# A change to a kernel

A Trainium2 kernel in raw Bass. Each change is traced through the code before it is run; then its result is given, and at the end why.

## The inputs

From the reference program:

~~~python
kernel_name = 'mk_xattn_seq_d1_seqx_r8_172d52'
_drawn_inputs = setup_inputs
def setup_inputs(seed: int=0):
    np.random.seed(seed)
    _w = jnp.asarray
    def _rec_inputs():
        import jax
        import jax.numpy as jnp
        _rk = jax.random.key(seed)
        x = 7.22e-05 + 1 * jax.random.normal(jax.random.fold_in(_rk, 1), (8, 100, 128), jnp.float32)
        _lenS = 100 - jax.random.randint(jax.random.fold_in(_rk, 7), (8,), 0, max(1, 100 // 4) + 1, jnp.int32)
        _lenS2 = 1444 - jax.random.randint(jax.random.fold_in(_rk, 8), (8,), 0, max(1, 1444 // 4) + 1, jnp.int32)
        _ctx_1024P = jax.random.normal(jax.random.fold_in(_rk, 11), (8, 16, 128), jnp.float32)
        _ctx_1024c = jax.random.dirichlet(jax.random.fold_in(_rk, 511), 0.3 * jnp.ones((16,), jnp.float32), (8, 1444))
        _ctx_1024t = jnp.einsum('bsk,bkd->bsd', _ctx_1024c, _ctx_1024P)
        _ctx_1024t = _ctx_1024t * jax.lax.rsqrt(jnp.mean(jnp.square(_ctx_1024t)) + 1e-12) * 0.953939
        ctx_1024 = 4.13588e-05 + 0.999923 * (_ctx_1024t + 0.3 * jax.random.normal(jax.random.fold_in(_rk, 611), (8, 1444, 128), jnp.float32))
        return (x, ctx_1024)
    x, ctx_1024 = _rec_inputs()
    def _L0_xattn_setup():
        import jax, jax.numpy as jnp
        import numpy as np
        N_HEAD, M_DIM, K_DIM, V_DIM = (16, 128, 64, 64)
        LN_EPS = 1e-05
        key = jax.random.key(seed)
        ks = jax.random.split(key, 10)
        B, L = (4, 256)
        q = jax.random.normal(ks[0], (B, L, M_DIM), dtype=jnp.float32)
        k = jax.random.normal(ks[1], (B, L, M_DIM), dtype=jnp.float32)
        v = jax.random.normal(ks[2], (B, L, M_DIM), dtype=jnp.float32)
        s = 1.0 / np.sqrt(M_DIM)
        W_qs = jax.random.normal(ks[3], (M_DIM, N_HEAD * K_DIM), dtype=jnp.float32) * s
        W_ks = jax.random.normal(ks[4], (M_DIM, N_HEAD * K_DIM), dtype=jnp.float32) * s
        W_vs = jax.random.normal(ks[5], (M_DIM, N_HEAD * V_DIM), dtype=jnp.float32) * s
        fc_w = jax.random.normal(ks[6], (N_HEAD * V_DIM, M_DIM), dtype=jnp.float32) * (1.0 / np.sqrt(N_HEAD * V_DIM))
        fc_b = jnp.zeros((M_DIM,), dtype=jnp.float32)
        ln_g = jnp.ones((M_DIM,), dtype=jnp.float32)
        ln_b = jnp.zeros((M_DIM,), dtype=jnp.float32)
        return {'q': q, 'k': k, 'v': v, 'W_qs': W_qs, 'W_ks': W_ks, 'W_vs': W_vs, 'fc_w': fc_w, 'fc_b': fc_b, 'ln_g': ln_g, 'ln_b': ln_b}
    _L0_xattn_all = _L0_xattn_setup()
    _L0_xattn_in = {k: v for k, v in _L0_xattn_all.items() if k in ('W_qs', 'W_ks', 'W_vs', 'fc_w', 'fc_b', 'ln_g', 'ln_b')}
    del _L0_xattn_all
    return {'x': x, 'ctx_1024': ctx_1024, 'L0_xattn_W_qs': _L0_xattn_in['W_qs'], 'L0_xattn_W_ks': _L0_xattn_in['W_ks'], 'L0_xattn_W_vs': _L0_xattn_in['W_vs'], 'L0_xattn_fc_w': _L0_xattn_in['fc_w'], 'L0_xattn_fc_b': _L0_xattn_in['fc_b'], 'L0_xattn_ln_g': _L0_xattn_in['ln_g'], 'L0_xattn_ln_b': _L0_xattn_in['ln_b']}
def setup_inputs(seed=0):
    import zlib
    import numpy as np
    out = dict(_drawn_inputs(seed))
    spreads = {'L0_xattn_fc_b': (0.0, 0.1), 'L0_xattn_ln_g': (1.0, 0.2), 'L0_xattn_ln_b': (0.0, 0.1)}
    factors = {}
    for name, (base, spread) in spreads.items():
        noise = np.random.default_rng([zlib.crc32(name.encode()), seed]).standard_normal(out[name].shape)
        drawn = base * np.exp(spread * noise) if base else spread * noise
        out[name] = jnp.asarray(drawn.astype(out[name].dtype))
    for name, factor in factors.items():
        out[name] = (out[name] * factor).astype(out[name].dtype)
    return out
~~~

## The kernel

This version passes the check below. Parts that the changes do not touch are left out, as marked.

~~~python
from contextlib import ExitStack
import concourse.bass as bass
from concourse import mybir
F32 = mybir.dt.float32
F32R = mybir.dt.float32r
ALU = mybir.AluOpType
ACT = mybir.ActivationFunctionType
AX = mybir.AxisListType
P = 128
HEADS = 16
WARM_UP = 6
KD = 64
TEMPERATURE = float(KD) ** 0.5
LN_EPS = 1e-5
SLOTS = 12
CHUNKS = 3
CS = SLOTS // CHUNKS
QG = 4
RING = 5
TBANKS = 2
GROUPS = [range(0, 3), range(3, 6), range(6, 9), range(9, 13)]
NG = len(GROUPS)
PRODUCT_SLOTS = [4, 4, 4, 5, 3, 4, 4, 4, 4, 3, 3, 2, 4]
PROJ_STEP = 4
SIDE = {2: [("q", 0)], PROJ_STEP: [("proj", 0)], 5: [("ctxT", 0)], 6: [("q", 1)], 7: [("ctxT", 1)], 8: [("q", 2)],
        9: [("ctxT", 2)], 11: [("q", 3)]}
NEXT = ("q", "ctxT")
PREV = ("proj",)
def cross_attention(nc, x, ctx, w_q, w_k, w_v, fc_w, fc_b, ln_g, ln_b, out):
    B, Q, D = x.shape
    K = ctx.shape[1]
    V = fc_w.shape[1]
    ROWS = HEADS * Q
    TILES = -(-ROWS // P)
    PAIRS = HEADS * KD // P
    WHALF = HEADS * KD // 2
    FULL, REST = divmod(K, SLOTS)
    assert max(SIDE) < TILES - 1
    assert D == P and V == P and Q <= P and REST == CS and TILES == GROUPS[-1].stop
    def keys_on(c):
        return FULL + 1 if c == 0 else FULL
    WIDTH = [CS * keys_on(c) for c in range(CHUNKS)]
    START = [sum(WIDTH[:c]) for c in range(CHUNKS)]
    assert sum(WIDTH) == K and max(WIDTH) <= 512
    def rows(t):
        return min(P, ROWS - P * t)
    def group_of(t):
        return next(g for g in range(NG) if t in GROUPS[g])
    def group_rows(g):
        return sum(rows(t) for t in GROUPS[g])
    def ready_heads(g):
        return P * GROUPS[g].start // Q
    NC = CHUNKS * TILES
    QBLOCKS = HEADS // QG
    QB = QG * Q
    def q_block_of(t):
        return (P * t + rows(t) - 1) // QB
    def step_entries(t):
        return [("s", t + 1, c) for c in range(CHUNKS)] + [(kind, t, n) for kind, n in SIDE.get(t, [])]
# ... lines 60 to 63 left out
    LAST_PROJ, LAST_PRODUCT = ("s", TILES, 0), ("s", TILES, 1)
# ... lines 65 to 69 left out
    LATE = {(0, 0): ("q", 2), (0, 1): ("wvT", 0), (0, 2): ("wvT", 1), (1, 0): ("q", 3), (1, 1): ("M", 0),
            (1, 2): ("M", 1), (2, 0): ("M", 2), (2, 1): ("M", 3), (2, 2): ("xT", 1)}
    LATE_STEPS = GROUPS[0].stop
    BY_ACT = [("wkT", 0), ("A", 1), ("wkT", 1), ("A", 3), ("wvT", 0), ("M", 0), ("M", 3)]
# ... lines 74 to 91 left out
    assert all(sum(len(PRODUCT[t]) for t in group) == SLOTS for group in GROUPS)
    def filled(e):
        return plain.index(e) + 1
    with ExitStack() as stack:
        def sb(name, shape, dt=F32):
            return stack.enter_context(nc.sbuf_tensor(name, shape, dt))
        def sem(name):
            return stack.enter_context(nc.semaphore(name))
        ident = sb("ident", [P, P])
        zeros = sb("zeros", [P, P])
        one = sb("one", [P, 1, 1])
        ctx_in = sb("ctx_in", [P, SLOTS, P])
        ctx_hi = sb("ctx_hi", [P, SLOTS, P], F32R)
        ctx_lo = sb("ctx_lo", [P, SLOTS, P], F32R)
        ctxT_hi = sb("ctxT_hi", [P, 2, K], F32R)
        ctxT_lo = sb("ctxT_lo", [P, 2, K], F32R)
        q_hi = sb("q_hi", [P, TILES * P], F32R)
        q_lo = sb("q_lo", [P, TILES * P], F32R)
        weights = sb("weights", [P, 2, K])
        wt_hi = [sb(f"wt_hi{i}", [P, SLOTS, group_rows(2 + i)], F32R) for i in range(2)]
        wt_lo = [sb(f"wt_lo{i}", [P, SLOTS, group_rows(2 + i)], F32R) for i in range(2)]
        mx = sb("mx", [P, TILES, CHUNKS])
        neg_max = sb("neg_max", [P, TILES])
        row_sum = sb("row_sum", [P, TILES, CHUNKS])
        total = sb("total", [P, TILES])
        recip = sb("recip", [P, TILES])
        recip_rows = sb("recip_rows", [P, P * len(GROUPS[-1])])
        attended = sb("attended", [P, ROWS])
        A = sb("A", [P, HEADS, P])
        M = sb("M", [P, HEADS, P])
# ... lines 122 to 137 left out
        recip_line = nc.dram_tensor("recip_line", [NG, P * len(GROUPS[-1])], F32, kind="Internal").ap()
        ring = [stack.enter_context(nc.psum_tensor(f"ring{i}", [P, 512], F32)) for i in range(RING)]
        tbank = [stack.enter_context(nc.psum_tensor(f"tbank{i}", [P, CS, P], F32)) for i in range(TBANKS)]
        pv = stack.enter_context(nc.psum_tensor("pv", [P, 512], F32))
        banks = ring + [pv] + [bank[:, :, :].rearrange("p s r -> p (s r)") for bank in tbank]
        ident_zeroed, ident_ready = sem("ident_zeroed"), sem("ident_ready")
        filler_set = sem("filler_set")
        x_loaded, wv_loaded = sem("x_loaded"), sem("wv_loaded")
        wq_loaded = [sem(f"wq_loaded{i}") for i in range(2)]
        wk_loaded = [sem(f"wk_loaded{i}") for i in range(2)]
        fc_loaded, rows_loaded, ctx_loaded = sem("fc_loaded"), sem("rows_loaded"), sem("ctx_loaded")
        zeros_set = sem("zeros_set")
        start_filled = sem("start_filled")
        start_copied, start_copied_act = sem("start_copied"), sem("start_copied_act")
# ... lines 152 to 155 left out
        exp_done = sem("exp_done")
        wt_ready = sem("wt_ready")
        wt_hi_done = sem("wt_hi_done")
        wt_lo_done = sem("wt_lo_done")
# ... lines 160 to 173 left out
        def batches(eng, body):
            body(0, True, False)
            with eng.Fori(1, B - 1) as b:
                body(b, False, False)
            body(B - 1, False, True)
        def in_this_batch(kind, first, last):
            return not (first and kind in PREV) and not (last and kind in NEXT)
        def side_work(t, first, last):
            return [(kind, n) for kind, n in SIDE.get(t, []) if in_this_batch(kind, first, last)]
        def there(e, first, last):
            if e[0] == "s":
                return not (last and e[1] == TILES)
            return in_this_batch(e[0], first, last)
        def read_out(e, b):
            kind, t, n = e
            if kind == "s":
                return exp_done, b * NC + (CHUNKS * t + n + 1)
            if kind == "q":
                return q_lo_done, b * QBLOCKS + (QBLOCKS + n + 1)
            if kind == "ctxT":
                return ctxT_lo_done, b * CHUNKS + (CHUNKS + n + 1)
            return y_ready, b
        def copied(e):
            by_act = e in BY_ACT
            mine = [f for f in plain if (f in BY_ACT) == by_act]
            return (start_copied_act if by_act else start_copied), mine.index(e) + 1
        def start_read_out(e):
            if e[0] in ("s", "q", "ctxT"):
                n = CHUNKS * e[1] + e[2] if e[0] == "s" else e[1]
                return {"s": exp_done, "q": q_lo_done, "ctxT": ctxT_lo_done}[e[0]], n + 1
            return copied(e)
        def bank(e, first):
            return banks[first_bank[e] if first else bank_of[e]]
        def bank_free(e, b, first, last):
            if first:
                before = [f for f in first_order[:first_order.index(e)] if first_bank[f] == first_bank[e]]
                if not before:
                    return None
                f = before[-1]
                return start_read_out(f) if len(f) == 2 or f[0] == "s" else read_out(f, b)
            before = [f for f in order[:order.index(e)] if bank_of[f] == bank_of[e] and there(f, first, last)]
            if before:
                return read_out(before[-1], b)
            return read_out([f for f in order if bank_of[f] == bank_of[e]][-1], b - 1)
        def place(e):
            kind, n = e
            if kind in ("A", "M"):
                h = 8 * (n // 2) + n % 2
                heads = slice(h, h + 7, 2)
                return (A[:, heads, :], 1.0 / TEMPERATURE) if kind == "A" else (M[:, heads, :], 1.0)
            return (wkT if kind == "wkT" else wT)[:, 4 * n:4 * n + 4, :], 1.0
        block = stack.enter_context(nc.Block())
        def load_ctx(sp, b):
            sp.dma_start(ctx_in[0:FULL, :, :],
                         ctx[b, 0:SLOTS * FULL, :].rearrange("(p s) d -> p s d", s=SLOTS)).then_inc(ctx_loaded, 16)
            sp.dma_start(ctx_in[FULL:FULL + 1, 0:CS, :],
                         ctx[b, SLOTS * FULL:K, :].rearrange("(p s) d -> p s d", s=CS)).then_inc(ctx_loaded, 16)
        @block.sync
        def _(sp):
            sp.dma_start(w_in[:, 0:WHALF], w_q[:, 0:WHALF]).then_inc(wq_loaded[0], 16)
            sp.dma_start(x_in[:, :, :], x.rearrange("b q d -> q b d")).then_inc(x_loaded, 16)
            sp.dma_start(w_in[:, WHALF:], w_q[:, WHALF:]).then_inc(wq_loaded[1], 16)
            sp.dma_start(fc_in[:, :, :], fc_w.rearrange("(n p) d -> p n d", p=P)).then_inc(fc_loaded, 16)
            for n, row in enumerate((fc_b, ln_g, ln_b)):
                sp.dma_start(rows_in[:, n, :], row.rearrange("(a d) -> a d", a=1).broadcast_to([Q, P]))\
                  .then_inc(rows_loaded, 16)
            sp.wait_ge(start_filled, filled(("wqT", 1)))
            sp.dma_start(w_in[:, :], w_v).then_inc(wv_loaded, 16)
            def spread_reciprocals(b, g, first):
                n = len(GROUPS[g])
                sp.wait_ge(recip_ready, b * NG + g + 1)
                sp.dma_start(recip_line[g, 0:P * n].rearrange("(p t) -> p t", t=n),
                             recip[:, GROUPS[g].start:GROUPS[g].stop]).then_inc(recip_stored, 16)
                sp.wait_ge(recip_stored, b * 16 * NG + 16 * (g + 1))
                if not (first and g == 0):
                    sp.wait_ge(attended_done, b * NG + g)
                sp.dma_start(recip_rows[:, 0:P * n], recip_line[g:g + 1, 0:P * n].broadcast_to([P, P * n]))\
                  .then_inc(rows_spread, 16)
            def body(b, first, last):
                if not last:
                    sp.wait_ge(ctx_lo_done, b * CHUNKS + CHUNKS)
                    sp.wait_ge(ctxT_ready, b * CHUNKS + CHUNKS)
                    load_ctx(sp, b + 1)
                for g in range(NG):
                    spread_reciprocals(b, g, first)
            batches(sp, body)
            sp.wait_ge(result_ready, B - 1)
            sp.dma_start(out[0:B - 1].rearrange("b q d -> q b d"), z[:, 0:B - 1, :]).then_inc(stored, 16)
            sp.wait_ge(result_ready, B)
            sp.dma_start(out[B - 1], z[:, B - 1, :]).then_inc(stored, 16)
            sp.wait_ge(stored, 32)
        @block.gpsimd
        def _(pool):
            pool.memset(ident[:, :], 0.0).then_inc(ident_zeroed, 1)
            pool.wait_ge(ident_zeroed, 1)
            pool.affine_select(out=ident[:, :], in_=ident[:, :], compare_op=ALU.not_equal, fill=1.0, base=0,
                               pattern=[[-1, P]], channel_multiplier=1).then_inc(ident_ready, 1)
            pool.memset(one[:, :, :], 1.0).then_inc(filler_set, 1)
            for part in (q_hi, q_lo):
                pool.memset(part[:, ROWS:TILES * P].bitcast(F32), 0.0).then_inc(filler_set, 1)
            def body(b, first, last):
                if first:
                    pool.wait_ge(filler_set, 1)
                pool.wait_ge(ctx_loaded, b * 32 + 32)
                for c in range(CHUNKS):
                    part = (slice(0, keys_on(c)), slice(CS * c, CS * c + CS))
                    if not first:
                        pool.wait_ge(pv_done, b * NG * CHUNKS + (c + 1 - CHUNKS))
                    pool.tensor_tensor(ctx_hi[part], ctx_in[part],
                                       one[0:keys_on(c), :, :].broadcast_to([keys_on(c), CS, P]), ALU.mult)\
                        .then_inc(ctx_hi_done, 1)
                    pool.wait_ge(ctx_hi_done, b * CHUNKS + c + 1)
                    pool.tensor_tensor(ctx_lo[part], ctx_in[part], ctx_hi[part].bitcast(F32), ALU.subtract)\
                        .then_inc(ctx_lo_done, 1)
                if first:
                    pool.wait_ge(x_loaded, 16)
                    pool.wait_ge(rows_loaded, 48)
                    pool.tensor_tensor(x_res[:, :, :], x_in[:, :, :],
                                       rows_in[:, 0:1, :].broadcast_to([Q, B, P]), ALU.add).then_inc(x_res_ready, 1)
            batches(pool, body)
        @block.tensor
        def _(pe):
            def wait_for_bank(e, b, first, last):
                free = bank_free(e, b, first, last)
                if free:
                    pe.wait_ge(*free)
            def scores(dst, parity, t, c):
                lhs = slice(P * t, P * t + P)
                keys = slice(START[c], START[c] + WIDTH[c])
                o = dst[:, 0:WIDTH[c]]
                pe.matmul(o, q_hi[:, lhs], ctxT_hi[:, parity, keys], start=True, stop=False)
                pe.matmul(o, q_hi[:, lhs], ctxT_lo[:, parity, keys], start=False, stop=False)
                pe.matmul(o, q_lo[:, lhs], ctxT_hi[:, parity, keys], start=False, stop=True).then_inc(scores_ready, 1)
            def transpose_ctx(dst, c):
                n = keys_on(c)
                for i in range(CS):
                    last = pe.transpose(dst[:, n * i:n * i + n], ctx_in[0:n, CS * c + i, :], ident[0:n, 0:n])
                last.then_inc(ctxT_ready, 1)
            def project_queries(dst, b, n):
                for i in range(QG):
                    last = pe.matmul(dst[:, Q * i:Q * i + Q], A[:, QG * n + i, :], xT[:, bass.ds(b * Q, Q)],
                                     start=True, stop=True)
                last.then_inc(q_ready, 1)
            def transpose_w(dst, source, n):
                for i in range(4):
                    pair = 4 * n + i
                    last = pe.transpose(dst[:, P * i:P * i + P], source[:, P * pair:P * pair + P], ident[:, :])
                return last
            def merge(dst, right, n):
                for i in range(4):
                    h = 8 * (n // 2) + 2 * i + n % 2
                    half = slice(KD * (h % 2), KD * (h % 2) + KD)
                    last = pe.matmul(dst[:, P * i:P * i + P], wT[half, h // 2, :], right[half, h // 2, :],
                                     start=True, stop=True)
                return last
            def start(e):
                dst = banks[first_bank[e]]
                wait_for_bank(e, 0, True, False)
                kind, n = e[0], e[1]
                if kind == "xT":
                    pe.wait_ge(x_loaded, 16)
                    for i in range(B // 2):
                        done = pe.transpose(dst[:, Q * i:Q * i + Q], x_in[:, B // 2 * n + i, :], ident[0:Q, 0:Q])
                elif kind in ("wqT", "wkT", "wvT"):
                    if kind == "wvT":
                        pe.wait_ge(wv_loaded, 16)
                    else:
                        pe.wait_ge((wq_loaded if kind == "wqT" else wk_loaded)[n], 16)
                    done = transpose_w(dst, wk_in if kind == "wkT" else w_in, n)
                elif kind == "A":
                    pe.wait_ge(*copied(("wqT", n // 2)))
                    pe.wait_ge(*copied(("wkT", n // 2)))
                    done = merge(dst, wkT, n)
                elif kind == "M":
                    pe.wait_ge(fc_loaded, 16)
                    pe.wait_ge(*copied(("wvT", n // 2)))
                    done = merge(dst, fc_in, n)
                elif kind == "ctxT":
                    pe.wait_ge(ctx_loaded, 32)
                    transpose_ctx(dst, n)
                elif kind == "q":
                    pe.wait_ge(*copied(("xT", 0)))
                    pe.wait_ge(*copied(("A", 2 * (n // 2))))
                    pe.wait_ge(*copied(("A", 2 * (n // 2) + 1)))
                    project_queries(dst, 0, n)
                else:
                    pe.wait_ge(ctxT_lo_done, e[2] + 1)
                    pe.wait_ge(q_lo_done, 1)
                    pe.wait_ge(filler_set, 3)
                    scores(dst, 0, 0, e[2])
                if kind not in ("ctxT", "q", "s"):
                    done.then_inc(start_filled, 1)
            pe.wait_ge(zeros_set, 1)
            for _ in range(WARM_UP):
# ... lines 368 to 371 left out
            def body(b, first, last):
                def next_scores(t, c):
                    e = ("s", t + 1, c)
                    dst = bank(e, first)
                    ahead = t == TILES - 1
                    tile, at = (0, b + 1) if ahead else (t + 1, b)
                    if c == 0 and (tile == 0 or q_block_of(tile) > q_block_of(tile - 1)):
                        pe.wait_ge(q_lo_done, at * QBLOCKS + q_block_of(tile) + 1)
                    if ahead:
                        pe.wait_ge(ctxT_lo_done, at * CHUNKS + c + 1)
                    wait_for_bank(e, b, first, last)
                    scores(dst, at % 2, tile, c)
                def transpose_weights(t, c):
                    k = CHUNKS * t + c
                    n = keys_on(c)
                    dst = tbank[k % TBANKS]
                    pe.wait_ge(exp_done, b * NC + k + 1)
                    if first and k < TBANKS:
                        wait_for_bank(("t", t, c), b, first, last)
                    else:
                        pe.wait_ge(wt_lo_done, b * NC + (k - TBANKS + 1 if k >= TBANKS else -((NC - 1 - k) % TBANKS)))
                    for i in range(CS):
                        at = START[c] + n * i
                        r = rows(t) if i else P
                        done = pe.transpose(dst[0:n, i, 0:r], weights[0:r, t % 2, at:at + n], ident[0:r, 0:r])
                    done.then_inc(wt_ready, 1)
                def side(t, kind, n):
                    dst = bank((kind, t, n), first)
                    wait_for_bank((kind, t, n), b, first, last)
                    if kind == "q":
                        project_queries(dst, b + 1, n)
                    elif kind == "ctxT":
                        pe.wait_ge(ctx_loaded, b * 32 + 64)
                        transpose_ctx(dst, n)
                    else:
                        pe.wait_ge(attended_done, b * NG)
                        project_out(dst, 0, HEADS)
                def context_product(t, part=None):
                    g = group_of(t)
                    if first and g == 0:
                        return
                    slots = PRODUCT[t]
                    if part is not None:
                        slots = slots[len(slots) * part // CHUNKS:len(slots) * (part + 1) // CHUNKS]
                    for s in slots:
                        c = s // CS
                        if s % CS == 0:
                            if g == 1:
                                pe.wait_ge(ctx_lo_done, b * CHUNKS + c + 1)
                            pe.wait_ge(wt_lo_done, b * NC + CHUNKS * (GROUPS[g].start - 1) + c + 1)
                        if s == 0 and first and g == 1:
                            pe.wait_ge(*start_read_out([e for e in first_order if first_bank[e] == PV_BANK][-1]))
                        elif s == 0:
                            pe.wait_ge(attended_done, b * NG + g - 1)
                        product(g - 1 if g else NG - 1, s)
                for t in range(TILES):
                    ahead = not (last and t == TILES - 1)
                    for c in range(CHUNKS):
# ... lines 430 to 436 left out
                        transpose_weights(t, c)
                        if first and t < LATE_STEPS:
                            start(LATE[t, c])
                        if not ahead:
                            context_product(t, c)
                    for kind, n in side_work(t, first, last):
                        side(t, kind, n)
                    if ahead:
                        context_product(t)
            def product(g, s, pv=pv):
                n = keys_on(s // CS)
                w = group_rows(g)
                hi, lo = wt_hi[g % 2][0:n, s, 0:w], wt_lo[g % 2][0:n, s, 0:w]
                pe.matmul(pv[:, 0:w], ctx_hi[0:n, s, :], hi, start=(s == 0), stop=False)
                pe.matmul(pv[:, 0:w], ctx_lo[0:n, s, :], hi, start=False, stop=False)
                done = pe.matmul(pv[:, 0:w], ctx_hi[0:n, s, :], lo, start=False, stop=(s == SLOTS - 1))
                if s % CS == CS - 1:
                    done.then_inc(pv_done, 1)
            def project_out(dst, h0, h1):
                for h in range(h0, h1):
                    done = pe.matmul(dst[0:Q, 0:V], attended[:, Q * h:Q * h + Q], M[:, h, :],
                                     start=(h == 0), stop=(h == HEADS - 1))
                if h1 == HEADS:
                    done.then_inc(proj_ready, 1)
            batches(pe, body)
            for c in range(CHUNKS):
                if c == 0:
                    wait_for_bank(LAST_PRODUCT, B - 1, False, True)
                pe.wait_ge(wt_lo_done, B * NC - CHUNKS + c + 1)
                for s in range(CS * c, CS * c + CS):
                    product(NG - 1, s, bank(LAST_PRODUCT, False))
            pe.wait_ge(attended_done, B * NG - 1)
            project_out(bank(LAST_PROJ, False), ready_heads(2), ready_heads(3))
            pe.wait_ge(attended_done, B * NG)
            project_out(bank(LAST_PROJ, False), ready_heads(3), HEADS)
        @block.scalar
        def _(act):
            act.dma_start(wk_in[:, 0:WHALF], w_k[:, 0:WHALF]).then_inc(wk_loaded[0], 16)
            load_ctx(act, 0)
            act.dma_start(wk_in[:, WHALF:], w_k[:, WHALF:]).then_inc(wk_loaded[1], 16)
            def exp_chunk(src, b, t, c):
                act.activation(weights[:, t % 2, START[c]:START[c] + WIDTH[c]], src[:, 0:WIDTH[c]], ACT.Exp,
                               bias=neg_max[:, t:t + 1], accum_out=row_sum[:, t, c:c + 1]).then_inc(exp_done, 1)
            def q_high(src, b, n):
                act.wait_ge(q_ready, b * QBLOCKS + n + 1)
                act.activation(q_hi[:, QB * n:QB * n + QB], src[:, 0:QB], ACT.Copy).then_inc(q_hi_done, 1)
            def ctxT_high(src, b, c):
                act.wait_ge(ctxT_ready, b * CHUNKS + c + 1)
                act.activation(ctxT_hi[:, b % 2, START[c]:START[c] + WIDTH[c]], src[:, 0:WIDTH[c]], ACT.Copy)\
                   .then_inc(ctxT_hi_done, 1)
            def start(e):
                src = banks[first_bank[e]]
                if e[0] == "q":
                    q_high(src, 0, e[1])
                elif e[0] == "ctxT":
                    ctxT_high(src, 0, e[1])
                elif e[0] == "s":
                    if e[2] == 0:
                        act.wait_ge(max_ready, 1)
                    exp_chunk(src, 0, 0, e[2])
                elif e in BY_ACT:
                    act.wait_ge(start_filled, filled(e))
                    dst, scale = place(e)
                    act.activation(dst, src[:, :].rearrange("p (h d) -> p h d", h=4), ACT.Copy, scale=scale)\
                        .then_inc(start_copied_act, 1)
            for e in early:
                start(e)
            def sum_squares(count):
                act.wait_ge(mean_ready, count)
                act.activation(squared[:, :], y[:, :], ACT.Square, bias=neg_mean[:, 0:1], accum_out=squares[:, :])\
                   .then_inc(squares_ready, 1)
            def side(b, t, first, last):
                if t == PROJ_STEP + 1 and not first:
                    sum_squares(b)
                for kind, n in side_work(t, first, last):
                    src = bank((kind, t, n), first)
                    if kind == "q":
                        q_high(src, b + 1, n)
                    elif kind == "ctxT":
                        ctxT_high(src, b + 1, n)
            def body(b, first, last):
                for t in range(TILES):
                    g = group_of(t)
                    r = rows(t)
                    at = P * (t - GROUPS[g].start)
                    for c in range(CHUNKS):
                        k = CHUNKS * t + c
                        n = keys_on(c)
                        if t == GROUPS[g].start and not (first and g < 2):
                            act.wait_ge(pv_done, (b * NG + (g - 2)) * CHUNKS + c + 1)
                        act.wait_ge(wt_ready, b * NC + k + 1)
                        act.activation(wt_hi[g % 2][0:n, CS * c:CS * c + CS, at:at + r],
                                       tbank[k % TBANKS][0:n, :, 0:r], ACT.Copy).then_inc(wt_hi_done, 1)
                        if first and t < LATE_STEPS and c < CHUNKS - 1:
                            start(LATE[t, c])
                    if not (last and t == TILES - 1):
                        tile, bb = (0, b + 1) if t == TILES - 1 else (t + 1, b)
                        act.wait_ge(max_ready, bb * TILES + tile + 1)
                        for c in range(CHUNKS):
                            e = ("s", t + 1, c)
                            src = bank(e, first)
                            if tile == 0:
                                act.wait_ge(wt_ready, bb * NC + (c + 1 - CHUNKS))
                            exp_chunk(src, bb, tile, c)
                    if first and t < LATE_STEPS:
                        start(LATE[t, CHUNKS - 1])
                    side(b, t, first, last)
            batches(act, body)
            act.wait_ge(var_ready, B - 1)
            act.activation(std[:, 0:B - 1], var[:, 0:B - 1], ACT.Sqrt).then_inc(std_ready, 1)
            sum_squares(B)
            act.wait_ge(var_ready, B)
            act.activation(std[:, B - 1:B], var[:, B - 1:B], ACT.Sqrt).then_inc(std_ready, 1)
        @block.vector
        def _(dve):
            def chunk_maximum(src, b, t, c):
                dve.wait_ge(scores_ready, b * NC + (CHUNKS * t + c + 1))
                dve.tensor_reduce(mx[:, t, c:c + 1], src[:, 0:WIDTH[c]], AX.X, ALU.max).then_inc(chunk_max, 1)
            def tile_maximum(b, t):
                dve.wait_ge(chunk_max, b * NC + CHUNKS * (t + 1))
                dve.tensor_reduce(neg_max[:, t:t + 1], mx[:, t, :], AX.X, ALU.max, negate=True)\
                   .then_inc(max_ready, 1)
            def q_low(src, b, n):
                part = slice(QB * n, QB * n + QB)
                dve.wait_ge(q_hi_done, b * QBLOCKS + n + 1)
                dve.tensor_tensor(q_lo[:, part], src[:, 0:QB], q_hi[:, part].bitcast(F32), ALU.subtract)\
                   .then_inc(q_lo_done, 1)
            def ctxT_low(src, b, c):
                part = slice(START[c], START[c] + WIDTH[c])
                dve.wait_ge(ctxT_hi_done, b * CHUNKS + c + 1)
                dve.tensor_tensor(ctxT_lo[:, b % 2, part], src[:, 0:WIDTH[c]],
                                  ctxT_hi[:, b % 2, part].bitcast(F32), ALU.subtract).then_inc(ctxT_lo_done, 1)
            def attend(b, g, pv=pv):
                w = group_rows(g)
                at = P * GROUPS[g].start
                dve.wait_ge(rows_spread, b * NG * 16 + (g + 1) * 16)
                dve.wait_ge(pv_done, (b * NG + g) * CHUNKS + CHUNKS)
                n = len(GROUPS[g])
                by_tile = recip_rows[:, 0:P * n].rearrange("p (r t) -> p t r", t=n)
                full = w // P
                done = dve.tensor_tensor(attended[:, at:at + P * full].rearrange("p (t r) -> p t r", t=full),
                                         pv[:, 0:P * full].rearrange("p (t r) -> p t r", t=full),
                                         by_tile[:, 0:full, :], ALU.mult)
                if w > P * full:
                    done = dve.tensor_tensor(attended[:, at + P * full:at + w], pv[:, P * full:w],
                                             by_tile[:, full, 0:w - P * full], ALU.mult)
                done.then_inc(attended_done, 1)
            def normalise(src, b, count):
                dve.wait_ge(proj_ready, count)
                dve.scalar_tensor_tensor(y[:, :], src[0:Q, 0:V], 1.0, x_res[:, b, :], ALU.mult, ALU.add,
                                         accum_out=y_sum[:, :]).then_inc(y_ready, 1)
                dve.wait_ge(y_ready, count)
                dve.tensor_scalar(neg_mean[:, :], y_sum[:, :], -1.0 / V, None, ALU.mult).then_inc(mean_ready, 1)
                dve.wait_ge(mean_ready, count)
                dve.scalar_tensor_tensor(z[:, b, :], y[:, :], neg_mean[:, 0:1], rows_in[:, 1, :], ALU.add, ALU.mult)\
                   .then_inc(z_ready, 1)
            def variance(b, count):
                dve.wait_ge(squares_ready, count)
                dve.tensor_scalar(var[:, bass.ds(b, 1)], squares[:, :], 1.0 / V, LN_EPS, ALU.mult, ALU.add)\
                   .then_inc(var_ready, 1)
            def start(e):
                src = banks[first_bank[e]]
                if e[0] == "q":
                    q_low(src, 0, e[1])
                elif e[0] == "ctxT":
                    ctxT_low(src, 0, e[1])
                elif e[0] == "s":
                    chunk_maximum(src, 0, 0, e[2])
                    if e[2] == CHUNKS - 1:
                        tile_maximum(0, 0)
                elif e not in BY_ACT:
                    dve.wait_ge(start_filled, filled(e))
                    if e[0] == "xT":
                        w = B // 2 * Q
                        copy = dve.tensor_copy(xT[:, w * e[1]:w * e[1] + w], src[:, 0:w])
                    else:
                        dst, scale = place(e)
                        copy = dve.tensor_scalar(dst, src[:, :].rearrange("p (h d) -> p h d", h=4), scale, None,
                                                 ALU.mult)
                    copy.then_inc(start_copied, 1)
            dve.memset(zeros[:, :], 0.0).then_inc(zeros_set, 1)
            for e in early:
                start(e)
            def step_before(b, t, first, last):
                for kind, n in side_work(t, first, last):
                    src = bank((kind, t, n), first)
                    if kind == "q":
                        q_low(src, b + 1, n)
                    elif kind == "ctxT":
                        ctxT_low(src, b + 1, n)
                    else:
                        normalise(src, b - 1, b)
            def body(b, first, last):
                for t in range(TILES):
                    g = group_of(t)
                    r = rows(t)
                    at = P * (t - GROUPS[g].start)
                    def next_maximum(c):
                        if last and t == TILES - 1:
                            return
                        tile, bb = (0, b + 1) if t == TILES - 1 else (t + 1, b)
                        chunk_maximum(bank(("s", t + 1, c), first), bb, tile, c)
                        if c == CHUNKS - 1:
                            tile_maximum(bb, tile)
                    def low_half(c):
                        k = CHUNKS * t + c
                        n = keys_on(c)
                        hi = wt_hi[g % 2][0:n, CS * c:CS * c + CS, at:at + r]
                        dve.wait_ge(wt_hi_done, b * NC + k + 1)
                        dve.tensor_tensor(wt_lo[g % 2][0:n, CS * c:CS * c + CS, at:at + r],
                                          tbank[k % TBANKS][0:n, :, 0:r], hi.bitcast(F32), ALU.subtract)\
                           .then_inc(wt_lo_done, 1)
                    if t == GROUPS[g].start:
                        if g > 1:
                            attend(b, g - 2)
                        elif not first:
                            attend(b - 1, g + NG - 2)
                    next_maximum(0)
                    if t == PROJ_STEP + 2 and not first:
                        variance(b - 1, b)
                    low_half(0)
                    next_maximum(1)
                    if first and t < LATE_STEPS:
                        start(LATE[t, 0])
                    next_maximum(2)
                    low_half(1)
                    if first and t < LATE_STEPS:
                        start(LATE[t, 1])
                    step_before(b, t - 1, first, last)
                    low_half(2)
                    if first and t < LATE_STEPS:
                        start(LATE[t, CHUNKS - 1])
                    if t == GROUPS[g].stop - 1:
                        tiles = slice(GROUPS[g].start, GROUPS[g].stop)
                        dve.wait_ge(exp_done, b * NC + CHUNKS * GROUPS[g].stop)
                        dve.tensor_reduce(total[:, tiles], row_sum[:, tiles, :], AX.X, ALU.add).then_inc(total_ready, 1)
                        dve.wait_ge(total_ready, b * NG + g + 1)
                        dve.reciprocal(recip[:, tiles], total[:, tiles]).then_inc(recip_ready, 1)
                if first:
                    dve.wait_ge(x_res_ready, 1)
            batches(dve, body)
            def finish(b0, b1, count):
                dve.wait_ge(std_ready, count)
                dve.reciprocal(rstd[:, b0:b1], std[:, b0:b1]).then_inc(rstd_ready, 1)
                dve.wait_ge(rstd_ready, count)
                dve.wait_ge(z_ready, b1)
                for b in range(b0, b1):
                    dve.scalar_tensor_tensor(z[:, b, :], z[:, b, :], rstd[:, b:b + 1], rows_in[:, 2, :],
                                             ALU.mult, ALU.add).then_inc(result_ready, 1)
            attend(B - 1, NG - 2)
            finish(0, B - 1, 1)
# ... lines 688 to 691 left out
_INS = ["x", "ctx_1024", "L0_xattn_W_qs", "L0_xattn_W_ks", "L0_xattn_W_vs", "L0_xattn_fc_w", "L0_xattn_fc_b",
        "L0_xattn_ln_g", "L0_xattn_ln_b"]
def kernel(**inputs):
# ... lines 695 to 700 left out
    for name in _INS:
        a = _np.ascontiguousarray(inputs[name])
        arrays[f"in_{name}_dram"] = a
        args.append(nc.dram_tensor(f"in_{name}_dram", a.shape, _mybir.dt.from_np(a.dtype), kind="ExternalInput").ap())
    shape = inputs["x"].shape
    args.append(nc.dram_tensor("out_0_dram", shape, _mybir.dt.float32, kind="ExternalOutput").ap())
# ... lines 707 to 710 left out
~~~

## The check

Each version is built for the chip and then run in the instruction-level simulator with its race detector on. The run must end, and the outputs must be finite and agree with the reference within bounds. A version can fail by a data race, a semaphore race, a deadlock, NaN or inf, wrong values, a read of memory that it has not written, or a refusal by the build. The simulator fills memory that was never written with NaN and refuses most reads of bytes that still belong to an earlier tile.

## Change 1, to the kernel above

~~~diff
--- before.py
+++ after.py
@@ -34,14 +34,20 @@
     TILES = -(-ROWS // P)
     PAIRS = HEADS * KD // P
     WHALF = HEADS * KD // 2
-    FULL, REST = divmod(K, SLOTS)
+    FULL = SLOTS - 1
+    REST = K - P * FULL
+    STACK = 3 * REST
+    LOW = slice(64, 64 + REST)
     assert max(SIDE) < TILES - 1
-    assert D == P and V == P and Q <= P and REST == CS and TILES == GROUPS[-1].stop
-    def keys_on(c):
-        return FULL + 1 if c == 0 else FULL
-    WIDTH = [CS * keys_on(c) for c in range(CHUNKS)]
-    START = [sum(WIDTH[:c]) for c in range(CHUNKS)]
-    assert sum(WIDTH) == K and max(WIDTH) <= 512
+    assert D == P and V == P and Q <= P and TILES == GROUPS[-1].stop
+    assert 32 < REST and STACK <= P and LOW.stop <= STACK and LOW.start % 32 == 0
+    def full_slots(c):
+        return range(CS * c, min(CS * c + CS, FULL))
+    def keys_of(s):
+        return slice(P * s, P * s + P) if s < FULL else slice(P * FULL, K)
+    WIDTH = [512, 512, K - 1024]
+    START = [0, 512, 1024]
+    assert CS * P == 512 and 0 < WIDTH[-1] <= 512
     def rows(t):
         return min(P, ROWS - P * t)
     def group_of(t):
@@ -101,15 +107,19 @@
         zeros = sb("zeros", [P, P])
         one = sb("one", [P, 1, 1])
         ctx_in = sb("ctx_in", [P, SLOTS, P])
-        ctx_hi = sb("ctx_hi", [P, SLOTS, P], F32R)
-        ctx_lo = sb("ctx_lo", [P, SLOTS, P], F32R)
+        ctx_hi = sb("ctx_hi", [P, FULL, P], F32R)
+        ctx_lo = sb("ctx_lo", [P, FULL, P], F32R)
+        rest_hi = sb("rest_hi", [P, P], F32R)
+        rest_cut = sb("rest_cut", [P, P])
+        ctx_rest = sb("ctx_rest", [P, P], F32R)
+        cut = sb("cut", [P, 1])
         ctxT_hi = sb("ctxT_hi", [P, 2, K], F32R)
         ctxT_lo = sb("ctxT_lo", [P, 2, K], F32R)
         q_hi = sb("q_hi", [P, TILES * P], F32R)
         q_lo = sb("q_lo", [P, TILES * P], F32R)
         weights = sb("weights", [P, 2, K])
         wt_hi = [sb(f"wt_hi{i}", [P, SLOTS, group_rows(2 + i)], F32R) for i in range(2)]
-        wt_lo = [sb(f"wt_lo{i}", [P, SLOTS, group_rows(2 + i)], F32R) for i in range(2)]
+        wt_lo = [sb(f"wt_lo{i}", [P, FULL, group_rows(2 + i)], F32R) for i in range(2)]
         mx = sb("mx", [P, TILES, CHUNKS])
         neg_max = sb("neg_max", [P, TILES])
         row_sum = sb("row_sum", [P, TILES, CHUNKS])
@@ -142,6 +152,8 @@
         banks = ring + [pv] + [bank[:, :, :].rearrange("p s r -> p (s r)") for bank in tbank]
         ident_zeroed, ident_ready = sem("ident_zeroed"), sem("ident_ready")
         filler_set = sem("filler_set")
+        cut_filled, cut_ready = sem("cut_filled"), sem("cut_ready")
+        rest_hi_done, rest_cut_done, ctx_rest_done = sem("rest_hi_done"), sem("rest_cut_done"), sem("ctx_rest_done")
         x_loaded, wv_loaded = sem("x_loaded"), sem("wv_loaded")
         wq_loaded = [sem(f"wq_loaded{i}") for i in range(2)]
         wk_loaded = [sem(f"wk_loaded{i}") for i in range(2)]
@@ -224,10 +236,11 @@
             return (wkT if kind == "wkT" else wT)[:, 4 * n:4 * n + 4, :], 1.0
         block = stack.enter_context(nc.Block())
         def load_ctx(sp, b):
-            sp.dma_start(ctx_in[0:FULL, :, :],
-                         ctx[b, 0:SLOTS * FULL, :].rearrange("(p s) d -> p s d", s=SLOTS)).then_inc(ctx_loaded, 16)
-            sp.dma_start(ctx_in[FULL:FULL + 1, 0:CS, :],
-                         ctx[b, SLOTS * FULL:K, :].rearrange("(p s) d -> p s d", s=CS)).then_inc(ctx_loaded, 16)
+            sp.dma_start(ctx_in[:, 0:FULL, :],
+                         ctx[b, 0:P * FULL, :].rearrange("(p s) d -> p s d", s=FULL)).then_inc(ctx_loaded, 16)
+            for copy in range(3):
+                sp.dma_start(ctx_in[REST * copy:REST * copy + REST, FULL, :], ctx[b, P * FULL:K, :])\
+                  .then_inc(ctx_loaded, 16)
         @block.sync
         def _(sp):
             sp.dma_start(w_in[:, 0:WHALF], w_q[:, 0:WHALF]).then_inc(wq_loaded[0], 16)
@@ -271,17 +284,36 @@
             pool.memset(one[:, :, :], 1.0).then_inc(filler_set, 1)
             for part in (q_hi, q_lo):
                 pool.memset(part[:, ROWS:TILES * P].bitcast(F32), 0.0).then_inc(filler_set, 1)
+            pool.memset(cut[:, :], 1.0).then_inc(cut_filled, 1)
+            pool.wait_ge(cut_filled, 1)
+            for half in (0, LOW.start):
+                pool.affine_select(out=cut[half:half + 64, :], in_=cut[half:half + 64, :], compare_op=ALU.is_ge,
+                                   fill=0.0, base=-REST, pattern=[[0, 1]], channel_multiplier=1).then_inc(cut_ready, 1)
+            def stack_rest(b, first):
+                rest = ctx_in[0:STACK, FULL, :]
+                pool.tensor_tensor(rest_hi[0:STACK, :], rest, one[0:STACK, 0, :].broadcast_to([STACK, P]), ALU.mult)\
+                    .then_inc(rest_hi_done, 1)
+                if first:
+                    pool.wait_ge(cut_ready, 2)
+                pool.wait_ge(rest_hi_done, b + 1)
+                pool.tensor_tensor(rest_cut[0:STACK, :], rest_hi[0:STACK, :].bitcast(F32),
+                                   cut[0:STACK, :].broadcast_to([STACK, P]), ALU.mult).then_inc(rest_cut_done, 1)
+                pool.wait_ge(rest_cut_done, b + 1)
+                pool.tensor_tensor(ctx_rest[0:STACK, :], rest, rest_cut[0:STACK, :], ALU.subtract)\
+                    .then_inc(ctx_rest_done, 1)
             def body(b, first, last):
                 if first:
                     pool.wait_ge(filler_set, 1)
-                pool.wait_ge(ctx_loaded, b * 32 + 32)
+                pool.wait_ge(ctx_loaded, b * 64 + 64)
                 for c in range(CHUNKS):
-                    part = (slice(0, keys_on(c)), slice(CS * c, CS * c + CS))
+                    n = len(full_slots(c))
+                    part = (slice(0, P), slice(CS * c, CS * c + n))
                     if not first:
                         pool.wait_ge(pv_done, b * NG * CHUNKS + (c + 1 - CHUNKS))
-                    pool.tensor_tensor(ctx_hi[part], ctx_in[part],
-                                       one[0:keys_on(c), :, :].broadcast_to([keys_on(c), CS, P]), ALU.mult)\
+                    pool.tensor_tensor(ctx_hi[part], ctx_in[part], one[:, :, :].broadcast_to([P, n, P]), ALU.mult)\
                         .then_inc(ctx_hi_done, 1)
+                    if c == CHUNKS - 1:
+                        stack_rest(b, first)
                     pool.wait_ge(ctx_hi_done, b * CHUNKS + c + 1)
                     pool.tensor_tensor(ctx_lo[part], ctx_in[part], ctx_hi[part].bitcast(F32), ALU.subtract)\
                         .then_inc(ctx_lo_done, 1)
@@ -305,9 +337,10 @@
                 pe.matmul(o, q_hi[:, lhs], ctxT_lo[:, parity, keys], start=False, stop=False)
                 pe.matmul(o, q_lo[:, lhs], ctxT_hi[:, parity, keys], start=False, stop=True).then_inc(scores_ready, 1)
             def transpose_ctx(dst, c):
-                n = keys_on(c)
                 for i in range(CS):
-                    last = pe.transpose(dst[:, n * i:n * i + n], ctx_in[0:n, CS * c + i, :], ident[0:n, 0:n])
+                    s = CS * c + i
+                    n = P if s < FULL else REST
+                    last = pe.transpose(dst[:, P * i:P * i + n], ctx_in[0:n, s, :], ident[0:n, 0:n])
                 last.then_inc(ctxT_ready, 1)
             def project_queries(dst, b, n):
                 for i in range(QG):
@@ -349,7 +382,7 @@
                     pe.wait_ge(*copied(("wvT", n // 2)))
                     done = merge(dst, fc_in, n)
                 elif kind == "ctxT":
-                    pe.wait_ge(ctx_loaded, 32)
+                    pe.wait_ge(ctx_loaded, 64)
                     transpose_ctx(dst, n)
                 elif kind == "q":
                     pe.wait_ge(*copied(("xT", 0)))
@@ -383,7 +416,6 @@
                     scores(dst, at % 2, tile, c)
                 def transpose_weights(t, c):
                     k = CHUNKS * t + c
-                    n = keys_on(c)
                     dst = tbank[k % TBANKS]
                     pe.wait_ge(exp_done, b * NC + k + 1)
                     if first and k < TBANKS:
@@ -391,9 +423,13 @@
                     else:
                         pe.wait_ge(wt_lo_done, b * NC + (k - TBANKS + 1 if k >= TBANKS else -((NC - 1 - k) % TBANKS)))
                     for i in range(CS):
-                        at = START[c] + n * i
+                        s = CS * c + i
                         r = rows(t) if i else P
-                        done = pe.transpose(dst[0:n, i, 0:r], weights[0:r, t % 2, at:at + n], ident[0:r, 0:r])
+                        if s < FULL:
+                            done = pe.transpose(dst[:, i, 0:r], weights[0:r, t % 2, keys_of(s)], ident[0:r, 0:r])
+                        else:
+                            thrice = weights[0:r, t % 2:t % 2 + 1, keys_of(s)].broadcast_to([r, 3, REST])
+                            done = pe.transpose(dst[0:STACK, i, 0:r], thrice, ident[0:r, 0:r])
                     done.then_inc(wt_ready, 1)
                 def side(t, kind, n):
                     dst = bank((kind, t, n), first)
@@ -401,7 +437,7 @@
                     if kind == "q":
                         project_queries(dst, b + 1, n)
                     elif kind == "ctxT":
-                        pe.wait_ge(ctx_loaded, b * 32 + 64)
+                        pe.wait_ge(ctx_loaded, b * 64 + 128)
                         transpose_ctx(dst, n)
                     else:
                         pe.wait_ge(attended_done, b * NG)
@@ -444,12 +480,15 @@
                     if ahead:
                         context_product(t)
             def product(g, s, pv=pv):
-                n = keys_on(s // CS)
                 w = group_rows(g)
-                hi, lo = wt_hi[g % 2][0:n, s, 0:w], wt_lo[g % 2][0:n, s, 0:w]
-                pe.matmul(pv[:, 0:w], ctx_hi[0:n, s, :], hi, start=(s == 0), stop=False)
-                pe.matmul(pv[:, 0:w], ctx_lo[0:n, s, :], hi, start=False, stop=False)
-                done = pe.matmul(pv[:, 0:w], ctx_hi[0:n, s, :], lo, start=False, stop=(s == SLOTS - 1))
+                if s < FULL:
+                    hi, lo = wt_hi[g % 2][:, s, 0:w], wt_lo[g % 2][:, s, 0:w]
+                    pe.matmul(pv[:, 0:w], ctx_hi[:, s, :], hi, start=(s == 0), stop=False)
+                    pe.matmul(pv[:, 0:w], ctx_lo[:, s, :], hi, start=False, stop=False)
+                    done = pe.matmul(pv[:, 0:w], ctx_hi[:, s, :], lo, start=False, stop=False)
+                else:
+                    done = pe.matmul(pv[:, 0:w], ctx_rest[0:STACK, :], wt_hi[g % 2][0:STACK, s, 0:w],
+                                     start=False, stop=True)
                 if s % CS == CS - 1:
                     done.then_inc(pv_done, 1)
             def project_out(dst, h0, h1):
@@ -521,12 +560,11 @@
                     at = P * (t - GROUPS[g].start)
                     for c in range(CHUNKS):
                         k = CHUNKS * t + c
-                        n = keys_on(c)
                         if t == GROUPS[g].start and not (first and g < 2):
                             act.wait_ge(pv_done, (b * NG + (g - 2)) * CHUNKS + c + 1)
                         act.wait_ge(wt_ready, b * NC + k + 1)
-                        act.activation(wt_hi[g % 2][0:n, CS * c:CS * c + CS, at:at + r],
-                                       tbank[k % TBANKS][0:n, :, 0:r], ACT.Copy).then_inc(wt_hi_done, 1)
+                        act.activation(wt_hi[g % 2][:, CS * c:CS * c + CS, at:at + r],
+                                       tbank[k % TBANKS][:, :, 0:r], ACT.Copy).then_inc(wt_hi_done, 1)
                         if first and t < LATE_STEPS and c < CHUNKS - 1:
                             start(LATE[t, c])
                     if not (last and t == TILES - 1):
@@ -640,12 +678,16 @@
                             tile_maximum(bb, tile)
                     def low_half(c):
                         k = CHUNKS * t + c
-                        n = keys_on(c)
-                        hi = wt_hi[g % 2][0:n, CS * c:CS * c + CS, at:at + r]
+                        n = len(full_slots(c))
+                        part = slice(CS * c, CS * c + n)
                         dve.wait_ge(wt_hi_done, b * NC + k + 1)
-                        dve.tensor_tensor(wt_lo[g % 2][0:n, CS * c:CS * c + CS, at:at + r],
-                                          tbank[k % TBANKS][0:n, :, 0:r], hi.bitcast(F32), ALU.subtract)\
-                           .then_inc(wt_lo_done, 1)
+                        done = dve.tensor_tensor(wt_lo[g % 2][:, part, at:at + r], tbank[k % TBANKS][:, 0:n, 0:r],
+                                                 wt_hi[g % 2][:, part, at:at + r].bitcast(F32), ALU.subtract)
+                        if n < CS:
+                            both = wt_hi[g % 2][LOW, FULL, at:at + r]
+                            done = dve.tensor_tensor(both, tbank[k % TBANKS][LOW, n, 0:r], both.bitcast(F32),
+                                                     ALU.subtract)
+                        done.then_inc(wt_lo_done, 1)
                     if t == GROUPS[g].start:
                         if g > 1:
                             attend(b, g - 2)
~~~

### Trace

1. Hunks in order.
 - Constants: `FULL` = 11, `REST` = 1444 − 1408 = 36, `STACK` = 108, `LOW` = 64..99; `WIDTH` = 512, 512, 420; `START` = 0, 512, 1024.
 - Buffers: `ctx_hi`, `ctx_lo` and `wt_lo` drop to 11 slots; `rest_hi`, `rest_cut`, `ctx_rest` and `cut` are new.
 - Five new semaphores.
 - `load_ctx`: four DMAs, so 64 per batch.
 - Pool: builds `cut`, adds `stack_rest`, changes the `ctx_loaded` wait.
 - PE: `transpose_ctx`, two `ctx_loaded` waits, `transpose_weights` with a tripled source, and a one-matmul `product` for slot 11.
 - ACT: high copy over all 128 partitions.
 - DVE: `low_half` gains an in-place subtract on `LOW`.

2. Asserts and key order. 32 < 36, 108 ≤ 128, `LOW.stop` 100 ≤ 108 and 64 % 32 = 0 all hold. Slot s < 11 at partition p holds key 11p + s, and slot 11 holds keys 1408..1443. `transpose_ctx` puts slot s at column 128·(s − 4c) within chunk c, so chunk 2 fills 384 + 36 = 420 columns, which is `WIDTH[2]`. `keys_of(s)` gives the same columns, 128s.., with slot 11 at 1408..1443. A 512-wide score or context transpose fills exactly one 2 KiB bank. Scores, exp, `ctxT` and transposed weights agree on the order.

3. Does the stacked row compute all three terms for each of the 36 keys? The copies lie at 0..35, 36..71 and 72..107. The first `affine_select` keeps 1 where p − 36 ≥ 0, so `cut` is 0 on 0..35 and 1 on 36..63. If channels count from the operand's first partition, the second gives 0 on 64..99 and 1 on 100..127. Then `ctx_rest` = rest − cut·hi is the high part on 0..35 and 64..99 (rounded on the F32R write), and the low part on 36..63 and 100..107. The weights are high everywhere except 64..99, where they are low.
 - Keys 0..27: hi·hi at p, lo·hi at p + 36 (36..63), hi·lo at p + 72 (72..99).
 - Keys 28..35: hi·hi at 28..35, hi·lo at 64..71, lo·hi at 100..107.
 Each key gets each term once. The Trainium skill does not say how `affine_select` counts channels on a slice at partition 64; the two-half form fits only the relative count.

4. DMA counts. `load_ctx(act, 0)` brings `ctx_loaded` to 64; Pool waits 64 at b = 0, and PE's start waits 64. For batch 1, PE waits 128 with b = 0, and Pool waits 1·64 + 64 = 128. At b = 7 Pool waits 512 = 8·64. SP issues the next load only after `ctx_lo_done` ≥ 3b + 3, which follows Pool's full wait, so two loads never share the count. `ctx_in[108:128, 11]` is unwritten; slot 11 is read only as `[0:36]` by PE and `[0:108]` by Pool.

5. Can SP overwrite `ctx_in` while `stack_rest` reads it? `ctx_rest_done` is never waited on. The chunk-2 `ctx_lo` instruction follows `stack_rest` in Pool's queue and increments `ctx_lo_done`. The Trainium skill's GPSIMD page says that a core starts instruction N+1 only after its share of N, and that completion needs all eight cores. `ctx_lo` covers all 128 partitions, so every core's share of the subtract precedes that increment. The same argument covers PE's read of `ctx_rest`: `if g == 1: pe.wait_ge(ctx_lo_done, ...)` waits at s = 8 for 3b + 3, and s = 11 follows.

6. Pool's own dependencies. `rest_hi` → `rest_cut` is waited through `rest_hi_done` ≥ b + 1, and `rest_cut` → `ctx_rest` through `rest_cut_done` ≥ b + 1. `cut` is filled behind `cut_filled`, and the halves behind `cut_ready` ≥ 2. For the next batch, rewriting `ctx_rest` needs the old readers finished: the chunk-2 wait is `pv_done` ≥ 12b, and the twelfth increment of batch b − 1 comes from its group 3, slot 11, which reads `ctx_rest`. Rewriting `rest_cut` sits behind that same wait, hence behind the earlier subtract through `ctx_lo_done` and PE.

7. The tripled transpose. `weights[0:r, t % 2:t % 2 + 1, keys_of(s)]` is `[r, 1, 36]`, broadcast to `[r, 3, 36]`, 108 elements per partition, with output `[108, r]`. Partitions come from dim 0, and the zero step is a later dim of a read, so the stated operand rule is met. Whether the builder takes a three-dimensional transpose source is not shown.

8. Does ACT read PSUM nobody wrote? `tbank[k % TBANKS][:, :, 0:r]` spans 128 partitions, while slot 3 of chunk 2 has only 108 written. k = 2 uses bank 0, filled at k = 0 by chunk 0 over 128 partitions, four slots and 128 columns; k = 5 uses bank 1, filled at k = 1 likewise. So partitions 108..127 hold old finite weights. The Trainium skill states that a `first_mm` clear touches bits, not data. The copies land in `wt_hi[108:128, 11]`, which `product` never reads, as it takes `[0:STACK]`.

9. The in-place DVE subtract. It reads PSUM `tbank[LOW, 3, 0:r]` and SBUF `wt_hi[LOW, 11, ...]`: one PSUM tensor input, start partition 64, 36 lanes, one free dim in each operand. `dve.wait_ge(wt_hi_done, b * NC + k + 1)` stands ahead of both instructions. The increment is on the second; the first writes `wt_lo` slots 8..10. The VectorE queue is strict FIFO per the Trainium skill, and a held or pipelined second instruction still trails the first, as with the two halves of `attend`. PE reuses the bank and reads `wt_hi` only after `wt_lo_done`: for group 0 slot 11 that is CHUNKS·(3 − 1) + 3 = 9 at b = 0, the count after tile 2. Two groups later ACT's overwrite waits `pv_done`, which sits behind that read.

10. `product`. `start` is at s = 0; `stop` stays at s = 11, now on the single matmul with K = 108 and w = 384 or 448. Increments fall at s = 3, 7 and 11, three per group as before. `wt_lo` with 11 slots is indexed only for s < 11, and `ctx_hi` likewise. `full_slots(2)` has three members, so Pool and DVE touch slots 8..10.

11. Space. `ctx_hi`, `ctx_lo` shrink by 1,024 bytes, `wt_lo` by 3,328; the new tensors take about 1,540 plus padding. The total falls.

12. Left-out lines (among them 60–63, 65–69, 74–91 and 430–436) could use removed names; nothing printed shows it. On the printed lines every count closes and each new read has an ordered writer. The riskiest accesses are ACT's wide `tbank` read, closed by the full writes at k = 0 and 1, and `ctx_rest`, closed by `ctx_lo_done` from the later Pool instruction. What remains open is builder acceptance of the broadcast transpose and channel numbering in `affine_select`. The forecast is a pass.

Verdict before the run: it passes the check (chance of passing: 77 in 100).

### Result

The version was refused by the build.

~~~text
AssertionError: matmul: the stationary operand (lhsT) lowers to [[2888, 128], [0, 3], [1, 36]], which must be a [K, M] pattern with exactly one free dimension (got 3 dims including the partition dim); slice or rearrange lhsT so its free dims merge (the compiler back end: "RHS AP can only have one free dimension")
  line 500, in _: batches(pe, body)
  line 187, in batches: body(0, True, False)
  line 473, in body: transpose_weights(t, c)
  line 432, in transpose_weights: done = pe.transpose(dst[0:STACK, i, 0:r], thrice, ident[0:r, 0:r])
~~~

## Trying a fix

The message refuses the stationary operand of a matmul: `[[2888, 128], [0, 3], [1, 36]]` has two free dimensions where one is allowed. It comes from `thrice`, added by change 1. The step 2888 is 2 × 1444, one row of `weights`; 128 is `r`, and `broadcast_to([r, 3, REST])` gives the zero step of count 3 over 36 columns. `pe.transpose` passes that source as `lhsT`. Step 7 left the question open. One repair is to supply 108 adjacent columns. Three separate transposes would write from partitions 0, 36 and 72, and 36 and 72 are no column-tile starts. So `weights` gets 72 more columns, which ACT fills from the same scores without adding them to `row_sum`. No other printed matmul or transpose takes a broadcast stationary operand.

~~~diff
--- before.py
+++ after.py
@@ -118,5 +118,5 @@
         q_hi = sb("q_hi", [P, TILES * P], F32R)
         q_lo = sb("q_lo", [P, TILES * P], F32R)
-        weights = sb("weights", [P, 2, K])
+        weights = sb("weights", [P, 2, K + 2 * REST])
         wt_hi = [sb(f"wt_hi{i}", [P, SLOTS, group_rows(2 + i)], F32R) for i in range(2)]
         wt_lo = [sb(f"wt_lo{i}", [P, FULL, group_rows(2 + i)], F32R) for i in range(2)]
@@ -429,5 +429,5 @@
                             done = pe.transpose(dst[:, i, 0:r], weights[0:r, t % 2, keys_of(s)], ident[0:r, 0:r])
                         else:
-                            thrice = weights[0:r, t % 2:t % 2 + 1, keys_of(s)].broadcast_to([r, 3, REST])
+                            thrice = weights[0:r, t % 2, P * FULL:P * FULL + STACK]
                             done = pe.transpose(dst[0:STACK, i, 0:r], thrice, ident[0:r, 0:r])
                     done.then_inc(wt_ready, 1)
@@ -515,4 +515,8 @@
             act.dma_start(wk_in[:, WHALF:], w_k[:, WHALF:]).then_inc(wk_loaded[1], 16)
             def exp_chunk(src, b, t, c):
+                if c == CHUNKS - 1:
+                    rest = src[:, WIDTH[c] - REST:WIDTH[c]].rearrange("p (a k) -> p a k", a=1)
+                    act.activation(weights[:, t % 2, K:K + 2 * REST].rearrange("p (a k) -> p a k", a=2),
+                                   rest.broadcast_to([P, 2, REST]), ACT.Exp, bias=neg_max[:, t:t + 1])
                 act.activation(weights[:, t % 2, START[c]:START[c] + WIDTH[c]], src[:, 0:WIDTH[c]], ACT.Exp,
                                bias=neg_max[:, t:t + 1], accum_out=row_sum[:, t, c:c + 1]).then_inc(exp_done, 1)
~~~

The source becomes 108 contiguous columns, 1408..1515. Its two extra copies precede the accumulating exp in ACT's queue, so `exp_done` still covers them and its counts stay. Existing `wt_ready` waits protect their reuse. The extra 576 bytes per partition fit within what the change freed. The new risk is the broadcast PSUM input to ACT; the hidden risks are the `affine_select` channel count and later build checks. A pass is likely. Chance of passing: 80 in 100.

The patched version failed with a data race.

~~~text
RaceCondition: Serialization hazard (Pool instruction with Q7 core 0 reading SBUF partitions 64-79 then Pool instruction with Q7 core 4 reading SBUF partitions 64-79): the earlier instruction is Pool instruction #13 and engine Pool is only synchronized with Pool instructions through #11 when the current instruction issues; two Q7 cores both reading, or both writing, the same 16 SBUF partitions at the same time can corrupt data and hang the Pool engine (seen on trn2 hardware). Make the Pool engine wait for the earlier instruction's completion before it issues the current one.
Earlier instruction:
I-193 :  PL TensorScalarAffineSelect out=[dt.float32@cut_set+64:[[1, 64], [1, 1]]] in=[R[Pool_zero], dt.float32@cut_set+64:[[1, 64], [1, 1]]] base=-36 pattern=[[0, 1]] channel_multiplier=1 compare_op=AluOpType.is_ge fill_value=nan  update:S[cut_ready]++1
Current instruction:
[cut]
~~~

### A second try, on top of the first

The first try's fault is gone: the build now accepts the transpose, and a race that it hid shows. Pool instruction #13, I-193, is the second `affine_select`, which reads `cut` from partition 64. Q7 cores are counted from the operand's start, so core 0 serves partitions 64-79 there. The current instruction is cut from the message; by the code the next Pool instruction is the first `ctx_hi` product, which starts at partition 0, so its core 4 reads 64-79 of `ctx_in`. Between them stand waits on `filler_set` and `ctx_loaded`, neither of which covers #13; change 1 waits for `cut_ready` only inside `stack_rest`. The repair is that wait directly after the loop, ahead of every later Pool instruction. No other printed Pool instruction starts above partition 0.

~~~diff
--- before.py
+++ after.py
@@ -290,4 +290,5 @@
                 pool.affine_select(out=cut[half:half + 64, :], in_=cut[half:half + 64, :], compare_op=ALU.is_ge,
                                    fill=0.0, base=-REST, pattern=[[0, 1]], channel_multiplier=1).then_inc(cut_ready, 1)
+            pool.wait_ge(cut_ready, 2)
             def stack_rest(b, first):
                 rest = ctx_in[0:STACK, FULL, :]
~~~

Both increments of `cut_ready` come from the two `affine_select` instructions just ahead, so the wait for 2 ends and cannot deadlock. Every later Pool instruction starts at partition 0, with one core for each group of 16 partitions. The later wait for the same count stays true. The remaining risk is a second fault behind this one: ACT's broadcast input, the in-place subtract or `affine_select` channel numbering. A pass remains likely. Chance of passing: 81 in 100.

The patched version passed the check.

The run confirms both repairs together for the check; the patched version was not run on a chip. The patches cure both faults: the transpose reads real repeated columns, and the early `cut_ready` wait closes the hazard between Q7 cores. The first `ctx_hi` product can no longer overlap the making of `cut`; nothing of the change is lost. The wait could also stand in Pool's `body` under `if first:`, ahead of `ctx_hi`. The one inside `stack_rest` is now redundant.

## Why change 1 failed

A transpose takes its data as the stationary operand, which may have one free dim; the message states that limit. A step-0 repeat does not merge with the run behind it. Before the change every printed transpose source was one run.

The second rule is that Q7 cores are counted from an operand's start partition, so two instructions with different starts and no wait between them can put two cores on one group of 16 at the same time, both reading or both writing, which the message forbids. Before the change every printed Pool operand started at partition 0.

On a chip. The build refuses this version, so no program exists and nothing reaches a chip.

The trace in hindsight. Step 7 stopped short. It wrote out the pattern, `[r, 3, 36]` with "a later dim of a read", and held that "the stated operand rule is met". That holds, but the rule concerns the partition dim; the limit on the free dims of a stationary operand is a separate one. Step 12 then turned the question left open into a pass. The printed code gave a warning: other stationary operands, such as `q_hi[:, lhs]` and the old `weights[0:r, t % 2, at:at + n]`, have one free dim.

Step 6 missed the second fault. It checked which data each Pool instruction needs, and placed `cut_ready` ≥ 2 ahead of the reader of `cut`. It did not ask which core serves which partitions, so it passed over the `ctx_hi` product, which shares no data with `cut` but runs before that wait. Step 12's list of what remained open was therefore incomplete.

In step 11 the patched version adds 2 × 72 × 4 = 576 bytes per partition for `weights`, and the total still falls.

To carry over. When a change gives `pe.transpose` or the `lhsT` of `pe.matmul` a broadcast or multi-dim source, write out the lowered pattern and check that its free dims merge into one; a step-0 repeat in front of a run does not merge. When it starts a Pool operand above partition 0, also check the Pool instructions before and after it that start elsewhere: where two of them put different cores on the same 16 partitions, both reading or both writing, Pool must wait for the earlier to complete before it issues the later, even where the two share no data.
